# Earlier start of the first node wave after boot, with the root-weight transpose moved to another PSUM bank, and a softmax exponential split into two halves

A Trainium2 kernel in raw Bass, reviewed for correctness before it was run.

## The reference

~~~python
import numpy as np
import jax
import jax.numpy as jnp
def _softmax(x, axis=-1):
    return jax.nn.softmax(x, axis=axis)
def _gelu(x):
    return jax.nn.gelu(x, approximate=True)
def _silu(x):
    return jax.nn.silu(x)
def _sigmoid(x):
    return jax.nn.sigmoid(x)
def _layernorm(x, axis=-1, eps=1e-05):
    m = jnp.mean(x, axis=axis, keepdims=True)
    v = jnp.var(x, axis=axis, keepdims=True)
    return (x - m) / jnp.sqrt(v + eps)
def _scatter_add(tgt, idx, src, axis=0):
    return tgt.at[idx].add(src)
def _segment_sum(src, seg, n):
    return jax.ops.segment_sum(src, seg, n)
kernel_name = 'mk_gnn_preln_d2_gnn_r64_707eb5'
def setup_inputs(seed: int=0):
    np.random.seed(seed)
    _w = jnp.asarray
    def _rec_inputs():
        import jax
        import jax.numpy as jnp
        _gk = jax.random.key(seed)
        x = -0.0005121 + 1.001 * jax.random.normal(jax.random.fold_in(_gk, 1), (100000, 32), jnp.float32)
        src = jax.random.randint(jax.random.fold_in(_gk, 2), (50000,), 0, 100000, jnp.int32)
        dst = jnp.minimum((100000 * jax.random.uniform(jax.random.fold_in(_gk, 3), (50000,)) ** 2.0).astype(jnp.int32), 99999)
        _o = jnp.argsort(dst, stable=True)
        src = src[_o]
        dst = dst[_o]
        edge_attr_2 = jax.random.uniform(jax.random.fold_in(_gk, 11), (50000, 2), jnp.float32, 0.0, 1)
        return (x, src, dst, edge_attr_2)
    x, src, dst, edge_attr_2 = _rec_inputs()
    def _L0_gnn_setup():
        import jax, jax.numpy as jnp
        import numpy as np
        N_NODES = 100000
        N_EDGES = 50000
        IN_CH = 32
        OUT_CH = 32
        DIM = 2
        KSIZE = 3
        def _basis(pseudo):
            p = jnp.clip(pseudo, 0.0, 1.0)
            grid = jnp.linspace(0.0, 1.0, KSIZE, dtype=p.dtype)
            dist = jnp.abs(p[:, :, None] - grid[None, None, :])
            b = jnp.maximum(1.0 - dist * (KSIZE - 1), 0.0)
            basis = jnp.einsum('ea,eb->eab', b[:, 0], b[:, 1])
            return basis.reshape(p.shape[0], -1)
        key = jax.random.key(seed)
        k1, k2, k3, k4, k5, k6 = jax.random.split(key, 6)
        x = jax.random.normal(k1, (N_NODES, IN_CH), dtype=jnp.float32)
        pseudo = jax.random.uniform(k2, (N_EDGES, DIM), dtype=jnp.float32)
        weight = jax.random.normal(k3, (KSIZE * KSIZE, IN_CH, OUT_CH), dtype=jnp.float32) / np.sqrt(IN_CH)
        root_w = jax.random.normal(k4, (OUT_CH, IN_CH), dtype=jnp.float32) / np.sqrt(IN_CH)
        root_b = jax.random.normal(k5, (OUT_CH,), dtype=jnp.float32) * 0.01
        edge_index = jax.random.randint(k6, (2, N_EDGES), 0, N_NODES, dtype=jnp.int64)
        return {'x': x, 'pseudo': pseudo, 'weight': weight, 'root_w': root_w, 'root_b': root_b, 'edge_index': edge_index}
    _L0_gnn_all = _L0_gnn_setup()
    _L0_gnn_in = {k: v for k, v in _L0_gnn_all.items() if k in ('weight', 'root_w', 'root_b')}
    del _L0_gnn_all
    def _L1_gnn_setup():
        import jax, jax.numpy as jnp
        import numpy as np
        H, C = (8, 32)
        N, E = (100000, 25000)
        NEG_SLOPE = 0.2
        LN_EPS = 1e-05
        def layer_norm(x, g, b):
            mu = jnp.mean(x, axis=-1, keepdims=True)
            var = jnp.mean((x - mu) ** 2, axis=-1, keepdims=True)
            return (x - mu) * jax.lax.rsqrt(var + LN_EPS) * g + b
        def gat_conv(x, edge_index, W_gat, att_src, att_dst, bias_gat):
            n = x.shape[0]
            loops = jnp.arange(n, dtype=edge_index.dtype)
            ei = jnp.concatenate([edge_index, jnp.stack([loops, loops])], axis=1)
            src, dst = (ei[0], ei[1])
            xp = (x @ W_gat).reshape(n, H, C)
            a_src = jnp.einsum('nhc,hc->nh', xp, att_src)
            a_dst = jnp.einsum('nhc,hc->nh', xp, att_dst)
            alpha = jax.nn.leaky_relu(a_src[src] + a_dst[dst], NEG_SLOPE)
            m = jax.ops.segment_max(alpha, dst, num_segments=n)
            ea = jnp.exp(alpha - m[dst])
            denom = jax.ops.segment_sum(ea, dst, num_segments=n)
            attn = ea / (denom[dst] + 1e-16)
            msg = xp[src] * attn[..., None]
            out = jax.ops.segment_sum(msg, dst, num_segments=n)
            return out.mean(axis=1) + bias_gat
        key = jax.random.key(seed)
        ks = jax.random.split(key, 8)
        x = jax.random.normal(ks[0], (N, C), dtype=jnp.float32)
        edge_index = jax.random.randint(ks[1], (2, E), 0, N, dtype=jnp.int64)
        s = 1.0 / np.sqrt(C)
        W_gat = jax.random.normal(ks[2], (C, H * C), dtype=jnp.float32) * s
        att_src = jax.random.normal(ks[3], (H, C), dtype=jnp.float32) * s
        att_dst = jax.random.normal(ks[4], (H, C), dtype=jnp.float32) * s
        bias_gat = jnp.zeros((C,), jnp.float32)
        w1 = jax.random.normal(ks[5], (C, 128), dtype=jnp.float32) * s
        b1 = jnp.zeros((128,), jnp.float32)
        w2 = jax.random.normal(ks[6], (128, C), dtype=jnp.float32) / np.sqrt(128)
        b2 = jnp.zeros((C,), jnp.float32)
        g1 = jnp.ones((C,), jnp.float32)
        be1 = jnp.zeros((C,), jnp.float32)
        g2 = jnp.ones((C,), jnp.float32)
        be2 = jnp.zeros((C,), jnp.float32)
        return dict(x=x, edge_index=edge_index, W_gat=W_gat, att_src=att_src, att_dst=att_dst, bias_gat=bias_gat, w1=w1, b1=b1, w2=w2, b2=b2, g1=g1, be1=be1, g2=g2, be2=be2)
    _L1_gnn_all = _L1_gnn_setup()
    _L1_gnn_in = {k: v for k, v in _L1_gnn_all.items() if k in ('W_gat', 'att_src', 'att_dst', 'bias_gat', 'w1', 'b1', 'w2', 'b2', 'g1', 'be1', 'g2', 'be2')}
    del _L1_gnn_all
    return {'x': x, 'src': src, 'dst': dst, 'edge_attr_2': edge_attr_2, 'L0_gnn_weight': _L0_gnn_in['weight'], 'L0_gnn_root_w': _L0_gnn_in['root_w'], 'L0_gnn_root_b': _L0_gnn_in['root_b'], 'L1_gnn_W_gat': _L1_gnn_in['W_gat'], 'L1_gnn_att_src': _L1_gnn_in['att_src'], 'L1_gnn_att_dst': _L1_gnn_in['att_dst'], 'L1_gnn_bias_gat': _L1_gnn_in['bias_gat'], 'L1_gnn_w1': _L1_gnn_in['w1'], 'L1_gnn_b1': _L1_gnn_in['b1'], 'L1_gnn_w2': _L1_gnn_in['w2'], 'L1_gnn_b2': _L1_gnn_in['b2'], 'L1_gnn_g1': _L1_gnn_in['g1'], 'L1_gnn_be1': _L1_gnn_in['be1'], 'L1_gnn_g2': _L1_gnn_in['g2'], 'L1_gnn_be2': _L1_gnn_in['be2']}
def reference(x, src, dst, edge_attr_2, L0_gnn_weight, L0_gnn_root_w, L0_gnn_root_b, L1_gnn_W_gat, L1_gnn_att_src, L1_gnn_att_dst, L1_gnn_bias_gat, L1_gnn_w1, L1_gnn_b1, L1_gnn_w2, L1_gnn_b2, L1_gnn_g1, L1_gnn_be1, L1_gnn_g2, L1_gnn_be2):
    import jax
    import jax.numpy as jnp
    def _L0_gnn_ref(x, pseudo, weight, root_w, root_b, edge_index):
        import jax, jax.numpy as jnp
        import numpy as np
        N_NODES = 100000
        N_EDGES = 50000
        IN_CH = 32
        OUT_CH = 32
        DIM = 2
        KSIZE = 3
        def _basis(pseudo):
            p = jnp.clip(pseudo, 0.0, 1.0)
            grid = jnp.linspace(0.0, 1.0, KSIZE, dtype=p.dtype)
            dist = jnp.abs(p[:, :, None] - grid[None, None, :])
            b = jnp.maximum(1.0 - dist * (KSIZE - 1), 0.0)
            basis = jnp.einsum('ea,eb->eab', b[:, 0], b[:, 1])
            return basis.reshape(p.shape[0], -1)
        row, col = (edge_index[0], edge_index[1])
        basis = _basis(pseudo)
        messages = jnp.einsum('ek,ei,kio->eo', basis, x[row], weight)
        out = jnp.zeros((x.shape[0], weight.shape[2]), dtype=x.dtype).at[col].add(messages)
        degree = jnp.zeros((x.shape[0],), dtype=x.dtype).at[col].add(jnp.ones_like(col, dtype=x.dtype))
        out = out / jnp.maximum(degree, 1.0)[:, None]
        out = out + x @ root_w.T + root_b
        return out
    def _L1_gnn_ref(x, edge_index, W_gat, att_src, att_dst, bias_gat, w1, b1, w2, b2, g1, be1, g2, be2):
        import jax, jax.numpy as jnp
        import numpy as np
        H, C = (8, 32)
        N, E = (100000, 25000)
        NEG_SLOPE = 0.2
        LN_EPS = 1e-05
        def layer_norm(x, g, b):
            mu = jnp.mean(x, axis=-1, keepdims=True)
            var = jnp.mean((x - mu) ** 2, axis=-1, keepdims=True)
            return (x - mu) * jax.lax.rsqrt(var + LN_EPS) * g + b
        def gat_conv(x, edge_index, W_gat, att_src, att_dst, bias_gat):
            n = x.shape[0]
            loops = jnp.arange(n, dtype=edge_index.dtype)
            ei = jnp.concatenate([edge_index, jnp.stack([loops, loops])], axis=1)
            src, dst = (ei[0], ei[1])
            xp = (x @ W_gat).reshape(n, H, C)
            a_src = jnp.einsum('nhc,hc->nh', xp, att_src)
            a_dst = jnp.einsum('nhc,hc->nh', xp, att_dst)
            alpha = jax.nn.leaky_relu(a_src[src] + a_dst[dst], NEG_SLOPE)
            m = jax.ops.segment_max(alpha, dst, num_segments=n)
            ea = jnp.exp(alpha - m[dst])
            denom = jax.ops.segment_sum(ea, dst, num_segments=n)
            attn = ea / (denom[dst] + 1e-16)
            msg = xp[src] * attn[..., None]
            out = jax.ops.segment_sum(msg, dst, num_segments=n)
            return out.mean(axis=1) + bias_gat
        h = gat_conv(x, edge_index, W_gat, att_src, att_dst, bias_gat)
        h = layer_norm(h + x, g1, be1)
        ff = jax.nn.relu(h @ w1 + b1) @ w2 + b2
        return layer_norm(ff + h, g2, be2)
    edge_index = jnp.stack([src, dst])
    h = jnp.maximum(_layernorm(x, axis=-1), 0.0)
    x = x + _L0_gnn_ref(h, edge_attr_2, L0_gnn_weight, L0_gnn_root_w, L0_gnn_root_b, edge_index)
    h = jnp.maximum(_layernorm(x, axis=-1), 0.0)
    x = x + _L1_gnn_ref(h, edge_index, L1_gnn_W_gat, L1_gnn_att_src, L1_gnn_att_dst, L1_gnn_bias_gat, L1_gnn_w1, L1_gnn_b1, L1_gnn_w2, L1_gnn_b2, L1_gnn_g1, L1_gnn_be1, L1_gnn_g2, L1_gnn_be2)
    return x
_drawn_inputs = setup_inputs
def setup_inputs(seed=0):
    import zlib
    import numpy as np
    out = dict(_drawn_inputs(seed))
    spreads = {'L1_gnn_bias_gat': (0.0, 0.1),
     'L1_gnn_b1': (0.0, 0.375),
     'L1_gnn_b2': (0.0, 0.1),
     'L1_gnn_g1': (1.0, 0.2),
     'L1_gnn_be1': (0.0, 0.1),
     'L1_gnn_g2': (1.0, 0.2),
     'L1_gnn_be2': (0.0, 0.1)}
    factors = {'L0_gnn_root_b': 6.909, 'L1_gnn_att_src': 3.348, 'L1_gnn_att_dst': 8.0}
    for name, (base, spread) in spreads.items():
        noise = np.random.default_rng([zlib.crc32(name.encode()), seed]).standard_normal(out[name].shape)
        drawn = base * np.exp(spread * noise) if base else spread * noise
        out[name] = jnp.asarray(drawn.astype(out[name].dtype))
    for name, factor in factors.items():
        out[name] = (out[name] * factor).astype(out[name].dtype)
    return out
~~~

## The kernel before

This version passed the check below.

Parts that the change does not touch are left out, as marked.

~~~python
import concourse.bass as bass
from concourse import mybir
from concourse.alu_op_type import AluOpType as ALU
from contextlib import ExitStack
F32 = mybir.dt.float32
I32 = mybir.dt.int32
ACT = mybir.ActivationFunctionType
AX = mybir.AxisListType
N, E, F, H, HID, KS = 100000, 50000, 32, 8, 128, 9
P = 125
TN = N // P
NB, NJ, CE = 5, 5, 16
SE = NJ * CE
TE = NB * SE
NC = NB * NJ
CN = TN // NC
W = CE * F
G = CE // 4
GF = 4 * F
WT = G * P
EPS = 1e-5
SLOPE = 0.2
DMAS = 16 * CE
N_BOOT = 6 * 4 + 2 + 2 + 2 + 3
UNITS = {"C": 4, "B": 3, "D": 3}
FIRST = {"C": 0, "B": 20, "D": 35}
OUT_DONE = [NB * 32 + 16 * NB * sum(j < n for n in UNITS.values()) for j in range(NJ)]
CREDIT = 4
# ... lines 29 to 45 left out
DIFF_T = (0, 3, 0, 3, 0)
NORMED = (2, 0)
HE = (0, 3, 4, 0, 3)
# ... lines 49 to 59 left out
PER = {name: dict(t=3 * n + (name != "C") * NJ * (3 if name == "B" else 2), c=3 * n + (name != "C") * NJ * 2, f=4 * n,
                  n=3 * n + (name != "C") * NJ, steps=4 * n + {"C": 2 * NJ, "B": 3 * NJ, "D": 3 * NJ + 1}[name])
       for name, n in UNITS.items()}
LOADED = [NB * 16 * (1 + sum(j < n for n in UNITS.values())) for j in range(NJ)]
def gnn_program(nc, x, src, dst, edge_attr, w0, root_w, root_b, w_gat, att_src, att_dst, bias_gat,
                w1, b1, w2, b2, g1, be1, g2, be2, out):
    x1_table = nc.dram_tensor("x1_table", [N + E, F], F32, kind="Internal").ap()
    x1_plain = nc.dram_tensor("x1_plain", [P, TN * F], F32, kind="Internal").ap()
    x1_dst = nc.dram_tensor("x1_dst", [NC, P, W], F32, kind="Internal").ap()
    base_dst = nc.dram_tensor("base_dst", [NC, P, W], F32, kind="Internal").ap()
# ... lines 70 to 74 left out
    with ExitStack() as ctx:
        sb = lambda name, shape, dt=F32: ctx.enter_context(nc.sbuf_tensor(name, shape, dt))
        ps = lambda name: ctx.enter_context(nc.psum_tensor(name, [128, 512], F32))
        sem = lambda name: ctx.enter_context(nc.semaphore(name))
# ... lines 79 to 135 left out
        T = [ps(f"T{i}") for i in range(2)]
        C = [ps(f"C{i}") for i in range(2)]
        V = [ps(f"V{i}") for i in range(4)]
        VE = [V[0], V[1], C[1], T[1]]
# ... lines 140 to 170 left out
        BOOT = 0
        @block.sync
        def _(sp):
# ... lines 174 to 186 left out
            for j in range(NJ):
                sp.dma_start(nodes[0:P, j, :], x_rows[:, j * 2 * W:(j + 1) * 2 * W]).then_inc(nodes_in[j], 16)
            sp.wait_ge(boot_dve, 1)
            ends = dst.rearrange("(c s) -> s c", s=SE)
            load(row_i[0:1, 0:NB * P], ends[0:1, :], ends_in, allow_slow_non_contiguous=True)
# ... lines 192 to 215 left out
            def a_chunk(b, j, more):
# ... lines 217 to 223 left out
                if more:
                    sp.wait_ge(nodes_out[j], (b + 1) * 32)
                    sp.dma_start(nodes[0:P, j, :], x_rows[:, bass.ds((c + NJ) * 2 * W, 2 * W)]).then_inc(nodes_in[j], 16)
            sp.wait_ge(boot_dve, 2)
            with sp.Fori(0, NB - 1) as b:
                for j in range(NJ):
# ... lines 230 to 305 left out
        def _(pool):
            pool.memset(ident[:, :], 0.0).then_inc(boot_pe, 1)
            pool.memset(w0_bd[:, :], 0.0).then_inc(boot_pool, 1)
            pool.memset(root_bd[:, :], 0.0).then_inc(boot_pool, 1)
            pool.memset(w1_q[:, :, :], 0.0).then_inc(boot_pool, 1)
            pool.wait_ge(boot_pe, 1)
            pool.affine_select(out=ident[:, :], in_=ident[:, :], compare_op=ALU.not_equal, fill=1.0, base=0,
                               pattern=[[-1, 128]], channel_multiplier=1).then_inc(boot_pool, 1)
# ... lines 314 to 333 left out
            with pool.Fori(0, NB) as b:
                for j in range(NJ):
                    pool.wait_ge(ring_filled, b * NJ + j + 1)
                    pool.sem_inc(cleared, 1)
                    for s in range(CE):
                        pool.indirect_dma_start(
# ... lines 340 to 362 left out
            with pool.Fori(0, NB) as b:
                for j in range(NJ):
                    pool.wait_ge(ring_filled, NC + b * NJ + j + 1)
                    pool.sem_inc(cleared, 1)
                    for s in range(CE):
                        pool.indirect_dma_start(
                            out=out[:, :], out_offset=bass.IndirectOffsetOnAxis(ap=index_out[0:P, j, s:s + 1], axis=0),
                            in_=ring[0:P, j, s * F:(s + 1) * F], in_offset=None,
                            bounds_check=last_row, oob_is_err=False).then_inc(ring_dma[j], 16)
        @block.tensor
        def _(pe):
            tq, cq, vq, fq = Uses(2), Uses(2), Uses(4), Uses(4)
            mm = nc.tensor.matmul
            pe.sem_inc(ring_used, NJ)
            def transpose(rows, then=None):
                at, bank = tq.next()
                pe.wait_ge(t_done, tq.room)
                for g in range(G):
                    i = nc.tensor.transpose(T[bank][:, g * P:(g + 1) * P], rows[:, g * GF:(g + 1) * GF], ident[0:P, 0:P])
                    i.then_inc(t_ready, 1) if g == G - 1 else None
                return at
            def product(cols_T, right, n=GF, bias=None, t_at=None, frees=None):
                at, bank = cq.next()
                pe.wait_ge(c_done, cq.room)
                if t_at is not None:
                    pe.wait_ge(t_done, t_at + 1 + CREDIT)
                if bias is not None:
                    mm(C[bank][0:P, :], ones[:, 0:P], bias_row[:, bias, :], start=True, stop=True, skip_group_check=True)
                for g in range(G):
                    i = mm(C[bank][0:P, g * n:(g + 1) * n], cols_T[:, g * P:(g + 1) * P], right,
                           start=bias is None, stop=True, skip_group_check=True)
                    if g == 0 and frees is not None:
                        i.then_inc(frees, 1)
                i.then_inc(c_ready, 1)
                return at
            pe.wait_ge(boot_pool, 6)
            pe.wait_ge(boot_dve, 2)
            for m in range(2):
                for q, (lo, hi) in enumerate(((0, 4 * P), (4 * P, NB * P))):
                    mm(V[2 * m + q][0:33, 0:hi - lo], ones[0:1, 0:33], row_s[0:1, m * NB * P + lo:m * NB * P + hi],
                       start=True, stop=True).then_inc(boot_pe, 1)
            pe.wait_ge(boot_dma, 16 * N_BOOT)
            nc.tensor.transpose(T[0][:, 0:GF], root_bd[:, :], ident[:, :]).then_inc(boot_pe, 1)
            pe.wait_ge(boot_dve, 4)
            pe.wait_ge(t_done, CREDIT)
            def hidden(nT, quarters=range(4)):
                for t in quarters:
                    at, bank = fq.next()
                    pe.wait_ge(f_done, fq.room)
                    mm(V[4 - fq.depth + bank][:, 0:WT], w1_q[:, t, :], nT, start=True, stop=True).then_inc(f_ready, 1)
            def back(nT):
                at, bank = cq.next()
                pe.wait_ge(c_done, cq.room)
                mm(C[bank][0:P, :], ones[:, 0:P], bias_row[:, 1, :], start=True, stop=True, skip_group_check=True)
                for g in range(G):
                    mm(C[bank][0:P, g * GF:(g + 1) * GF], nT[:, g * P:(g + 1) * P], center[:, :], start=False, stop=True, skip_group_check=True)
                for t in range(4):
                    pe.wait_ge(f_done, fq.at - 3 + t + 1 + CREDIT)
                    for g in range(G):
                        i = mm(C[bank][0:P, (4 * g + t) * F:(4 * g + t + 1) * F], hid[:, t, g * P:(g + 1) * P], w2_c[:, :],
                               start=False, stop=True, skip_group_check=True)
                i.then_inc(c_ready, 1)
            def to_T(cols_T, right, t_at, bias=None, plus=None):
                at, bank = tq.next()
                pe.wait_ge(t_done, tq.room)
# ... lines 428 to 432 left out
                for g in range(G):
                    i = mm(T[bank][0:P, g * GF:(g + 1) * GF], cols_T[:, g * P:(g + 1) * P], right, start=False, stop=True, skip_group_check=True)
                i.then_inc(t_ready, 1)
            def values(j, g, pieces):
                for q in pieces:
                    at, bank = vq.next()
                    pe.wait_ge(v_done, vq.room)
                    mm(V[bank][0:P, 0:3 * GF], hT[:, HE[j], g * P:(g + 1) * P], w0_bd[:, q * 3 * GF:(q + 1) * 3 * GF],
                       start=True, stop=True).then_inc(v_ready, 1)
            st_t, st = {}, {}
            def a_wave(jx, jh, jv, b):
# ... lines 444 to 459 left out
                def dense(k):
                    if jh is not None:
                        to_T(hT[:, k, :], root_bd[:, :], h[k], plus=nodes[0:P + 1, jh, (k - 1) * W:k * W])
                def weigh(g, *pieces):
                    if jv is not None:
                        if g == 0 and pieces[0] == 0:
                            pe.wait_ge(t_done, old + 1 + CREDIT)
                        values(jv, g, pieces)
                rows_T(0); rows_T(1)
                weigh(0, 0)
                t = center_rows(0)
                weigh(0, 1, 2)
                centred(0, t); dense(1)
                weigh(1, 0)
                rows_T(2)
                weigh(1, 1, 2)
                t = center_rows(1)
                weigh(2, 0)
                centred(1, t); dense(2)
                weigh(2, 1)
                t = center_rows(2)
                weigh(2, 2); weigh(3, 0)
                centred(2, t)
                weigh(3, 1, 2)
                if jh is not None:
                    st_t["h0"] = h[0]
            def a_block(b, first, last=False):
                for w in range(2 if last else NJ):
                    a_wave(None if last else w, None if first and w == 0 or last and w == 1 else (w - 1) % NJ,
                           None if first and w < 2 else (w - 2) % NJ, b)
            tq.restart(); cq.restart()
            a_block(0, True)
            tq.restart(); cq.restart(); vq.restart()
            lag_t, lags = tq.base - st_t["h0"], {k: cq.base - at for k, at in st.items()}
            with pe.Fori(0, NB - 1) as b:
                tq.loop(b, 8 * NJ); cq.loop(b, 3 * NJ); vq.loop(b, 12 * NJ)
                st_t["h0"] = tq.base - lag_t; st.update({k: cq.base - lag for k, lag in lags.items()})
                a_block(b + 1, False)
                tq.end(NB - 1, 8 * NJ); cq.end(NB - 1, 3 * NJ); vq.end(NB - 1, 12 * NJ)
            st_t["h0"] = tq.base - lag_t; st.update({k: cq.base - lag for k, lag in lags.items()})
            a_block(None, False, True)
            st.clear()
            tq.restart()
            for half in (0, 1):
                pe.wait_ge((tails_ready, carry_ready)[half], 1)
                for bb in range(NB):
                    at, bank = tq.next()
                    pe.wait_ge(t_done, tq.room)
                    if half == 0:
                        nc.tensor.transpose(T[bank][0:F + 1, 0:P], tails[0:P, bb * (F + 1):(bb + 1) * (F + 1)], ident[0:P, 0:P]).then_inc(t_ready, 1)
                    else:
                        nc.tensor.transpose(T[bank][0:P, 0:F + 1], a_carry[:, bb * P:(bb + 1) * P], ident[0:F + 1, 0:F + 1]).then_inc(t_ready, 1)
            def wave_products(wave, loaded, gathered):
                t = {}
# ... lines 514 to 535 left out
                if "n3" in wave:
                    back(xT[:, 2, :])
                if "e2" in wave and wave["e2"][0] == "B":
                    to_T(hT[:, 0, :], base_bd[:, :], bias=0, t_at=t["e2"])
                    product(hT[:, 0, :], att_bd[:, :, :].rearrange("f t h -> f (t h)"), n=8 * H)
# ... lines 541 to 570 left out
            for m in (1, 2):
                pe.wait_ge(tails_ready, m + 1)
                for k in range(0, 2 * NB, 4):
                    at, bank = tq.next()
                    pe.wait_ge(t_done, tq.room)
                    for i in range(k, min(k + 4, 2 * NB)):
                        tr = nc.tensor.transpose(T[bank][0:H, (i - k) * P:(i - k + 1) * P], tails[0:P, i * H:(i + 1) * H], ident[0:P, 0:P])
                    tr.then_inc(t_ready, 1)
                at, bank = tq.next()
                pe.wait_ge(t_done, tq.room)
                pe.wait_ge(carry_ready, m + 1)
                for i in range(2 * NB):
                    tr = nc.tensor.transpose(T[bank][0:P, i * H:(i + 1) * H], s_carry[i // NB][:, (i % NB) * P:(i % NB + 1) * P], ident[0:H, 0:H])
                tr.then_inc(t_ready, 1)
            tq.restart(); cq.restart(); vq.restart()
# ... lines 586 to 599 left out
            def e_block(x_block, y_block):
# ... lines 601 to 603 left out
                for j in range(NJ):
                    y2 = y and j > 0
                    if y2:
                        pe.wait_ge(row_ready, y_block * NJ + j)
# ... lines 608 to 614 left out
                    if x: x_values(j, 2)
                    if x and j + 1 < NJ: x_rows(j + 1, x_block * NJ + j + 1)
                    if x: x_values(j, 3)
                    if y2: back(xT[:, 2, :])
# ... lines 619 to 623 left out
                if x:
                    at, bank = tq.next()
                    pe.wait_ge(t_done, tq.room)
                    pe.wait_ge(tails_ready, 1 + 2 + x_block + 1)
                    nc.tensor.transpose(T[bank][:, 0:P], tails[0:P, 0:128], ident[0:P, 0:P]).then_inc(t_ready, 1)
                if y:
                    back(xT[:, 2, :])
                if x:
                    at, bank = tq.next()
                    pe.wait_ge(t_done, tq.room)
                    pe.wait_ge(carry_ready, 1 + 2 + x_block + 1)
                    nc.tensor.transpose(T[bank][0:P, 0:128], carry_row[:, :], ident[:, :]).then_inc(t_ready, 1)
            e_block(0, None)
            tq.restart(); cq.restart(); vq.restart(); fq.restart()
            with pe.Fori(0, NB - 1) as b:
                tq.loop(b, 2 * NJ + 2); cq.loop(b, NJ); vq.loop(b, 8 * NJ); fq.loop(b, 4 * NJ)
                e_block(b + 1, b)
                tq.end(NB - 1, 2 * NJ + 2); cq.end(NB - 1, NJ); vq.end(NB - 1, 8 * NJ); fq.end(NB - 1, 4 * NJ)
            e_block(None, NB - 1)
        @block.scalar
        def _(act):
            tq, cq, fq, nq = Uses(2), Uses(2), Uses(4), Uses()
            act.sem_inc(t_done, CREDIT)
            act.sem_inc(f_done, CREDIT)
            act.wait_ge(boot_dve, 4)
            def evac(to, rows=128, width=WT, func=ACT.Copy, **kw):
                at, bank = tq.next()
                act.wait_ge(t_ready, at + 1)
                nc.scalar.activation(to, T[bank][0:rows, 0:width], func, **kw).then_inc(t_done, 1)
            def square(k, rows=None):
                if rows is None:
                    at, bank = cq.next()
                    act.wait_ge(c_ready, at + 1)
                    rows = C[bank][0:P, :]
                nc.scalar.activation(unit(sq, k), rows, ACT.Square).then_inc(sq_ready, 1)
            def root(k):
                at, _ = nq.next()
                act.wait_ge(var_ready, at + 1)
                nc.scalar.activation(unit(std, k), unit(var, k), ACT.Sqrt, scale=1.0 / F, bias=cols[0:P, 3:4]).then_inc(std_ready, 1)
            def hidden(quarters=range(4)):
                for t in quarters:
                    at, bank = fq.next()
                    act.wait_ge(f_ready, at + 1)
                    nc.scalar.activation(hid[:, t, :], V[4 - fq.depth + bank][:, 0:WT], ACT.Relu, bias=cols[:, 0:1]).then_inc(f_done, 1)
            def affine():
                evac(xT[:, 2, :], func=ACT.Identity, scale=cols[:, 1:2], bias=cols[:, 2:3])
            def a_wave(jx, jh):
# ... lines 671 to 675 left out
                if h:
                    evac(nodes[0:P, jh, W:2 * W], rows=P, width=W)
                    act.wait_ge(t_done, tq.at + 1 + CREDIT)
                    act.sem_inc(nodes_ready, 1)
                if x: root(1); evac(xT[:, 2, :]); square(2)
            def a_block(first, last=False):
                for w in range(2 if last else NJ):
                    a_wave(None if last else w, None if first and w == 0 or last and w == 1 else (w - 1) % NJ)
            a_block(True)
            tq.restart(); cq.restart()
            with act.Fori(0, NB - 1) as b:
                tq.loop(b, 8 * NJ); cq.loop(b, 3 * NJ); nq.loop(b, 3 * NJ)
                a_block(False)
# ... lines 689 to 696 left out
            def wave_block(name, before):
                for wave in waves(name, before):
# ... lines 699 to 710 left out
                    if "e2" in wave:
                        if wave["e2"][0] == "B":
                            evac(nodes[0:P, wave["e2"][1], W:2 * W], rows=P, width=W)
                            act.wait_ge(t_done, tq.at + 1 + CREDIT)
                            act.sem_inc(base_ready, 1)
                        cq.next()
                    if "n3" in wave and "e1" in wave: root(3)
                    elif "n3" in wave: late.append(3)
                    if "e1" in wave: square(0)
            before = None
            for name in "CBD":
                per = PER[name]
                tq.restart(); cq.restart(); fq.restart()
                wave_block(name, before)
                with act.Fori(0, NB - 1) as b:
                    tq.loop(b, per["t"]); cq.loop(b, per["c"]); fq.loop(b, per["f"]); nq.loop(b, per["n"])
                    wave_block(name, name)
                    tq.end(NB - 1, per["t"]); cq.end(NB - 1, per["c"]); fq.end(NB - 1, per["f"]); nq.end(NB - 1, per["n"])
                before = name
            wave_block(None, "D")
            tq.restart()
            for m in range(2):
                if m == 1:
                    act.wait_ge(exp_in, 1)
                    nc.scalar.activation(beta[0:P, :], beta[0:P, :], ACT.Exp).then_inc(exp_ready, 1)
                    nc.scalar.activation(self_logit[0:P, :], self_logit[0:P, :], ACT.Exp, scale=-1.0).then_inc(exp_ready, 1)
                for k in range(0, 2 * NB, 4):
                    n = min(4, 2 * NB - k) * P
                    evac(s_ends[:, 1 + k * P:1 + k * P + n], rows=H, width=n)
                evac(carry[0:P, 0:2 * NB * H], rows=P, width=2 * NB * H)
            tq.restart(); cq.restart(); tq.depth, cq.depth, fq.depth = 1, 1, 2; fq.restart()
            def x_stage(c):
                nc.scalar.activation(stage[0:P, :], diff[0:P, bass.ds(c * W, W)], ACT.Copy).then_inc(stage_ready, 1)
            def e_block(x_block, y_block):
                x, y = x_block is not None, y_block is not None
                if x:
                    x_stage(x_block * NJ)
                    evac(hT[:, DIFF_T[0], :])
                for j in range(NJ):
                    y2, more = y and j > 0, x and j + 1 < NJ
                    if y2: affine()
                    if more: x_stage(x_block * NJ + j + 1)
                    if y:
                        act.wait_ge(sum_ready, y_block * NJ + j + 1)
                        square(2, unit(hrow, 1))
                    if y2: hidden((0, 1))
                    if y2 and j > 1: root(3)
                    if y: root(2)
                    if y2: hidden((2, 3))
# ... lines 760 to 767 left out
            tq.restart(); cq.restart(); fq.restart()
            with act.Fori(0, NB - 1) as b:
                tq.loop(b, 2 * NJ + 2); cq.loop(b, NJ); fq.loop(b, 4 * NJ); nq.loop(b, 2 * NJ)
                e_block(b + 1, b)
# ... lines 772 to 774 left out
        def _(dve):
            v = nc.vector
            steps = Uses()
            R = NB * P
# ... lines 779 to 781 left out
            def step(i):
                at, _ = steps.next()
                i.then_inc(dve_step, 1)
                dve.wait_ge(dve_step, at + 1)
            dve.sem_inc(c_done, CREDIT)
            dve.sem_inc(v_done, CREDIT)
            dve.sem_inc(msgs_done, CREDIT)
            v.memset(cols[:, 3:4], EPS)
            v.memset(bias_row[:, :, :], 0.0)
            v.memset(next_i[:, :], -1).then_inc(boot_dve, 1)
            for a, value in ((ones, 1.0), (gat_bd, 0.0), (center, 0.0), (att_bd, 0.0), (src_bd, 0.0),
                             (stage, 0.0), (cont, 0.0), (cont_next, 0.0), (row_cont, 0.0), (row_pass, 0.0),
# ... lines 794 to 796 left out
            for t in range(4):
                q = slice(t * F, (t + 1) * F)
                i = v.memset(center[q, q], 1.0 / F)
            step(i)
            dve.wait_ge(boot_pool, 6)
            step(v.tensor_tensor(center[:, :], ident[:, :], center[:, :], ALU.subtract))
            dve.wait_ge(ends_in, 64)
            v.tensor_copy(row_s, row_i[0:1, :]).then_inc(boot_dve, 1)
            dve.wait_ge(edges_in, 32)
            u = attr[0:P, :]
            hat = hats[0:P, :].rearrange("p (k t a) -> p a k t", a=2, k=3)
            of = lambda k: hats[0:P, k * 2 * TE:(k + 1) * 2 * TE]
            step(v.tensor_scalar(u, u, 1.0, 0.0, ALU.min, ALU.max))
            v.tensor_scalar(of(0), u, -2.0, 1.0, ALU.mult, ALU.add)
            v.tensor_scalar(of(1), u, 0.5, None, ALU.subtract)
            step(v.tensor_scalar(of(2), u, 1.0, 2.0, ALU.subtract, ALU.mult))
            v.tensor_scalar(of(0), of(0), 0.0, None, ALU.max)
            v.tensor_scalar(of(2), of(2), 1.0, 0.0, ALU.add, ALU.max)
# ... lines 815 to 828 left out
            v.tensor_tensor(blocks(tail), d, d[:, :, SE - 1:SE].to_broadcast([P, NB, SE]), ALU.is_equal)
            nxt, on, spare = hrow[0:P, 0, 0:NB], hrow[0:P, 1, 0:TE], hrow[0:P, 2, 0:TE]
            v.tensor_copy(nxt, next_i[0:P, :])
            step(v.tensor_copy(spare, scatter_to[0:P, :]))
            step(v.tensor_copy(on, cont_next[0:P, :]))
            step(v.tensor_tensor(on.rearrange("p (b s) -> p b s", b=NB)[:, :, SE - 1], d[:, :, SE - 1], nxt, ALU.is_equal))
            step(v.tensor_tensor(spare, spare, dst_f[0:P, :], ALU.subtract))
            step(v.tensor_tensor(spare, spare, on, ALU.mult))
            step(v.tensor_tensor(spare, spare, dst_f[0:P, :], ALU.add))
            v.tensor_copy(scatter_to[0:P, :], spare)
            dve.wait_ge(boot_pe, 5)
            for m in range(2):
                v.tensor_copy(row_f[:, m * NB * P:m * NB * P + 4 * P], V[2 * m][0:33, 0:4 * P])
                i = v.tensor_copy(row_f[:, m * NB * P + 4 * P:(m + 1) * NB * P], V[2 * m + 1][0:33, 0:P])
            step(i)
            v.tensor_tensor(row_cont[:, 1:R], row_f[:, 1:R], row_f[:, R:2 * R - 1], ALU.is_equal)
            step(v.tensor_tensor(whole, row_f[:, 0:R], row_f[:, R:2 * R], ALU.is_equal))
            v.tensor_tensor(row_pass[:, 1:R], row_cont[:, 1:R], whole[:, 0:R - 1], ALU.mult)
            v.tensor_tensor(row_pass_back[:, 0:R - 1], row_cont[:, 1:R], whole[:, 1:R], ALU.mult)
            dve.wait_ge(boot_dma, 16 * N_BOOT)
            dve.wait_ge(boot_pe, 6)
            step(v.tensor_copy(root_bd[:, :], T[0][:, 0:GF]))
            v.memset(var[:, :, :], 0.0).then_inc(boot_dve, 2)
            def spread(k):
                at, _ = nq.next()
                dve.wait_ge(sq_ready, at + 1)
                v.tensor_reduce(unit(var, k), slots(unit(sq, k)), AX.X, ALU.add).then_inc(var_ready, 1)
                return at
            def scale_of(k, at):
                dve.wait_ge(std_ready, at + 1)
                step(v.reciprocal(unit(rstd, k), unit(std, k)))
            def bank_ready():
                at, bank = cq.next()
                dve.wait_ge(c_ready, at + 1)
                return at, C[bank][0:P, :]
            def relu_rows(k, at):
                _, rows = bank_ready()
                scale_of(k, at)
                v.scalar_tensor_tensor(out=slots(unit(hrow, k)), in0=slots(rows), scalar=0.0, in1=wide(unit(rstd, k)),
                                       op0=ALU.max, op1=ALU.mult).then_inc(c_done, 1)
            def rows_over_std(k, at):
                at_c, rows = bank_ready()
                scale_of(k, at)
# ... lines 872 to 881 left out
            def make_weights():
# ... lines 883 to 887 left out
                for t in range(4):
                    q = slice(t * F, (t + 1) * F)
                    v.tensor_copy(att_bd[q, t, :], att_vec[q, :])
                    v.tensor_copy(src_bd[q, t, :], att_vec[q, 0:H])
                mean = hrow[:, 3, H * F:H * F + H]
                step(v.tensor_reduce(mean, heads(gat[:, :]), AX.X, ALU.add))
                step(v.tensor_scalar(mean, mean, 1.0 / F, None, ALU.mult))
                step(v.tensor_tensor(heads(tmp), heads(gat[:, :]), mean.unsqueeze(2).to_broadcast([128, H, F]), ALU.subtract))
                for t in range(4):
                    q = slice(t * F, (t + 1) * F)
                    i = v.tensor_scalar(gat_bd[q, :].rearrange("p (h t o) -> p h t o", h=H, t=4)[:, :, t, :], heads(hrow[q, 3, 0:H * F]),
                                        1.0 / H, None, ALU.mult)
# ... lines 900 to 904 left out
                step(v.tensor_scalar(m1, m1, 1.0 / F, None, ALU.mult))
                v.tensor_tensor(w2_c[:, :], w2_c[:, :], m1.to_broadcast([128, F]), ALU.subtract)
                for k in range(2):
                    m2 = hrow[0:1, 3, 301 + k:302 + k]
                    step(v.tensor_reduce(m2, bias_row[0:1, k, 0:F], AX.X, ALU.add))
                    step(v.tensor_scalar(m2, m2, 1.0 / F, None, ALU.mult))
                    step(v.tensor_tensor(bias_row[0:1, k, 0:F], bias_row[0:1, k, 0:F], m2.to_broadcast([1, F]), ALU.subtract))
                for k in range(2):
                    i = v.tensor_copy(bias_row[0:1, k, F:W].rearrange("p (s f) -> p s f", f=F),
                                      bias_row[0:1, k, 0:F].unsqueeze(1).to_broadcast([1, CE - 1, F]))
            def a_wave(x, cv):
                pending = []
                def products_of(g):
                    rq.next()
                    dve.wait_ge(msgs_done, rq.room)
                    for q in range(3):
                        at, bank = vq.next()
                        dve.wait_ge(v_ready, at + 1)
                        to = (g % 2) * KS * GF + q * 3 * GF
                        v.tensor_tensor(products[0:P, to:to + 3 * GF].rearrange("p (k o) -> p k o", o=F),
                                        V[bank][0:P, 0:3 * GF].rearrange("p (k o) -> p k o", o=F),
# ... lines 926 to 945 left out
                if back: sum_of()
            def a_block(b, first, last=False):
                for w in range(2 if last else NJ):
                    a_wave(not last, None if first and w < 2 else b * NJ + w - 2)
# ... lines 950 to 991 left out
            def logits_dst(c):
# ... lines 993 to 997 left out
                own = heads_of(self_logit)[:, :, now]
                v.tensor_tensor(own, logits[:, 0:H, :], heads_of(beta)[:, :, now], ALU.add).then_inc(c_done, 1)
                dve.wait_ge(c_done, cq.at + 1 + CREDIT)
                step(v.scalar_tensor_tensor(out=own, in0=own, scalar=SLOPE, in1=own, op0=ALU.mult, op1=ALU.max))
# ... lines 1002 to 1011 left out
            def wave_rows(name, b, w, wave):
# ... lines 1013 to 1029 left out
                if "e2" in wave:
# ... lines 1031 to 1033 left out
                    (logits_dst if phase == "B" else logits_src)(c)
                    if phase == "D" and j == NJ - 1:
                        here = bass.ds(b * SE - SE, SE) if name else slice(TE - SE, TE)
                        for h in range(H):
                            i = v.tensor_tensor_scan(heads_of(self_logit)[:, h, here], cont[0:P, here], heads_of(beta)[:, h, here], 0.0, ALU.mult, ALU.max)
                        step(i)
                if "e1" in wave:
# ... lines 1041 to 1075 left out
                for _ in range(0, 2 * NB, 4):
                    at, _ = tq.next()
                dve.wait_ge(t_done, at + 1 + CREDIT)
                v.tensor_tensor(s_in[0], s_ends[:, 0:R], row_cont[0:H, :], ALU.mult)
                v.memset(s_in[1][:, R - 1:R], 0.0)
                step(v.tensor_tensor(s_in[1][:, 0:R - 1], s_ends[:, R + 2:2 * R + 1], row_cont[0:H, 1:R], ALU.mult))
                v.tensor_tensor_scan(s_carry[0], row_pass[0:H, :], s_in[0], 0.0, ALU.mult, op)
                v.tensor_tensor_scan(s_carry[1][:, ::-1], row_pass_back[0:H, ::-1], s_in[1][:, ::-1], 0.0, ALU.mult, op).then_inc(carry_ready, 1)
                at, _ = tq.next()
                dve.wait_ge(t_done, at + 1 + CREDIT)
                for d, mask in enumerate((head, tail)):
                    step(v.tensor_tensor(by(masked), mask[0:P, :].rearrange("p (b s) -> p b s", b=NB).unsqueeze(1).to_broadcast([P, H, NB, SE]),
                                         carry[0:P, 0:2 * NB * H].rearrange("p (d b h) -> p d h b", d=2, h=H)[:, d].unsqueeze(3).to_broadcast([P, H, NB, SE]),
                                         ALU.mult))
                    step(v.tensor_tensor(a[0:P, :], a[0:P, :], masked[0:P, :], op))
            for j in range(4):
                dve.wait_ge(nodes_out[j], OUT_DONE[j])
                dve.wait_ge(ring_saved[j], NB * 32)
            v.memset(s_ends[:, 0:1], 0.0)
            to_segments(self_logit)
            join(self_logit, ALU.max)
            step(v.tensor_tensor(beta[0:P, :], beta[0:P, :], self_logit[0:P, :], ALU.subtract))
            dve.sem_inc(exp_in, 1)
            dve.wait_ge(exp_ready, 2)
            for h in range(H):
                i = v.tensor_tensor_scan(heads_of(denom)[:, h, :], cont[0:P, :], heads_of(beta)[:, h, :], 0.0, ALU.mult, ALU.add)
            step(i)
            to_segments(denom)
            join(denom, ALU.add)
            step(v.scalar_tensor_tensor(out=denom[0:P, :], in0=self_logit[0:P, :], scalar=1e-16, in1=denom[0:P, :], op0=ALU.add, op1=ALU.add))
            step(v.reciprocal(denom[0:P, :], denom[0:P, :]))
            step(v.tensor_tensor(beta[0:P, :], beta[0:P, :], denom[0:P, :], ALU.mult))
            for a in (tails_row, carry_last):
                i = v.memset(a[:, :], 0.0)
            step(i)
            dve.sem_inc(softmax_done, 1)
            tq.restart(); cq.restart(); vq.restart(); tq.depth, cq.depth = 1, 1; rq.restart()
            def x_products(c, g, pending):
                rq.next()
                dve.wait_ge(msgs_done, rq.room)
                for q in range(2):
                    at, bank = vq.next()
                    dve.wait_ge(v_ready, at + 1)
                    to = (g % 2) * H * GF + q * 512
                    v.tensor_tensor(weighted[0:P, to:to + 512].rearrange("p (h t o) -> p h t o", h=4, t=4),
                                    VE[bank][0:P, :].rearrange("p (h t o) -> p h t o", h=4, t=4),
                                    heads_of(beta)[:, 4 * q:4 * q + 4, bass.ds(c * CE + 4 * g, 4)].unsqueeze(3).to_broadcast([P, 4, 4, F]),
                                    ALU.mult).then_inc(v_done, 1)
                pending.append((g, at))
            def x_sum(c, pending):
                g, at = pending.pop(0)
                dve.wait_ge(v_done, at + 1 + CREDIT)
                v.tensor_reduce(diff[0:P, bass.ds(c * W + g * GF, GF)],
                                weighted[0:P, (g % 2) * H * GF:(g % 2 + 1) * H * GF].rearrange("p (h c) -> p c h", h=H),
                                AX.X, ALU.add).then_inc(msgs_done, 1)
            def e_block(x_block, y_block):
# ... lines 1132 to 1145 left out
                def y_finish(j):
# ... lines 1147 to 1150 left out
                    dve.wait_ge(ring_filled, NC + c + 1)
                    dve.sem_inc(rows_used, 1)
                for j in range(NJ):
                    cx = x_block * NJ + j if x else None
                    if y: y_sum(j)
                    if x: x_products(cx, 0, pending)
                    if y and j > 1: spreads["ff"] = spread(3)
                    if y: spreads["sum"] = spread(2)
                    if x: x_products(cx, 1, pending); x_sum(cx, pending)
                    if y: y_norm(j)
                    if x: x_products(cx, 2, pending); x_sum(cx, pending)
                    if y and j > 1: y_finish(j - 2)
                    if x: x_products(cx, 3, pending); x_sum(cx, pending); x_sum(cx, pending)
                if y:
# ... lines 1165 to 1188 left out
            with dve.Fori(0, NB - 1) as b:
                STEPS = 3 + 5 * NJ
# ... lines 1191 to 1195 left out
_INS = ["x", "src", "dst", "edge_attr_2", "L0_gnn_weight", "L0_gnn_root_w", "L0_gnn_root_b", "L1_gnn_W_gat",
        "L1_gnn_att_src", "L1_gnn_att_dst", "L1_gnn_bias_gat", "L1_gnn_w1", "L1_gnn_b1", "L1_gnn_w2", "L1_gnn_b2",
        "L1_gnn_g1", "L1_gnn_be1", "L1_gnn_g2", "L1_gnn_be2"]
def kernel(**inputs):
# ... lines 1200 to 1204 left out
    for name in _INS:
        a = np.ascontiguousarray(inputs[name])
        arrays[f"in_{name}"] = a
        args.append(nc.dram_tensor(f"in_{name}", a.shape, mybir.dt.from_np(a.dtype), kind="ExternalInput").ap())
    out = nc.dram_tensor("out_rows", (N, F), F32, kind="ExternalOutput").ap()
# ... lines 1210 to 1213 left out
~~~

## The change

The boot transpose of `root_bd` moves out of `T[0]` into unused columns of `V[3]`, so TensorE and ScalarE can start the first node wave while VectorE is still finishing its boot work. TensorE now waits for the finished `root_bd` only before wave 1, the first wave that multiplies by it. ScalarE waits only for the early boot constants. In the softmax, the subtraction and the exponential are cut into two halves of four heads each, so that VectorE's denominator scans overlap ScalarE's remaining exponentials.

~~~diff
--- before.py
+++ after.py
@@ -401,10 +401,9 @@
                 for q, (lo, hi) in enumerate(((0, 4 * P), (4 * P, NB * P))):
                     mm(V[2 * m + q][0:33, 0:hi - lo], ones[0:1, 0:33], row_s[0:1, m * NB * P + lo:m * NB * P + hi],
                        start=True, stop=True).then_inc(boot_pe, 1)
             pe.wait_ge(boot_dma, 16 * N_BOOT)
-            nc.tensor.transpose(T[0][:, 0:GF], root_bd[:, :], ident[:, :]).then_inc(boot_pe, 1)
-            pe.wait_ge(boot_dve, 4)
+            nc.tensor.transpose(V[3][:, 256:256 + GF], root_bd[:, :], ident[:, :]).then_inc(boot_pe, 1)
             pe.wait_ge(t_done, CREDIT)
             def hidden(nT, quarters=range(4)):
                 for t in quarters:
                     at, bank = fq.next()
@@ -484,8 +483,10 @@
                 if jh is not None:
                     st_t["h0"] = h[0]
             def a_block(b, first, last=False):
                 for w in range(2 if last else NJ):
+                    if first and w == 1:
+                        pe.wait_ge(boot_dve, 4)
                     a_wave(None if last else w, None if first and w == 0 or last and w == 1 else (w - 1) % NJ,
                            None if first and w < 2 else (w - 2) % NJ, b)
             tq.restart(); cq.restart()
             a_block(0, True)
@@ -644,9 +645,9 @@
         def _(act):
             tq, cq, fq, nq = Uses(2), Uses(2), Uses(4), Uses()
             act.sem_inc(t_done, CREDIT)
             act.sem_inc(f_done, CREDIT)
-            act.wait_ge(boot_dve, 4)
+            act.wait_ge(boot_dve, 2)
             def evac(to, rows=128, width=WT, func=ACT.Copy, **kw):
                 at, bank = tq.next()
                 act.wait_ge(t_ready, at + 1)
                 nc.scalar.activation(to, T[bank][0:rows, 0:width], func, **kw).then_inc(t_done, 1)
@@ -730,10 +731,12 @@
             wave_block(None, "D")
             tq.restart()
             for m in range(2):
                 if m == 1:
-                    act.wait_ge(exp_in, 1)
-                    nc.scalar.activation(beta[0:P, :], beta[0:P, :], ACT.Exp).then_inc(exp_ready, 1)
+                    for k in range(2):
+                        half = beta[0:P, k * H * TE // 2:(k + 1) * H * TE // 2]
+                        act.wait_ge(exp_in, k + 1)
+                        nc.scalar.activation(half, half, ACT.Exp).then_inc(exp_ready, 1)
                     nc.scalar.activation(self_logit[0:P, :], self_logit[0:P, :], ACT.Exp, scale=-1.0).then_inc(exp_ready, 1)
                 for k in range(0, 2 * NB, 4):
                     n = min(4, 2 * NB - k) * P
                     evac(s_ends[:, 1 + k * P:1 + k * P + n], rows=H, width=n)
@@ -846,9 +849,9 @@
             v.tensor_tensor(row_pass[:, 1:R], row_cont[:, 1:R], whole[:, 0:R - 1], ALU.mult)
             v.tensor_tensor(row_pass_back[:, 0:R - 1], row_cont[:, 1:R], whole[:, 1:R], ALU.mult)
             dve.wait_ge(boot_dma, 16 * N_BOOT)
             dve.wait_ge(boot_pe, 6)
-            step(v.tensor_copy(root_bd[:, :], T[0][:, 0:GF]))
+            step(v.tensor_copy(root_bd[:, :], V[3][:, 256:256 + GF]))
             v.memset(var[:, :, :], 0.0).then_inc(boot_dve, 2)
             def spread(k):
                 at, _ = nq.next()
                 dve.wait_ge(sq_ready, at + 1)
@@ -1093,16 +1096,18 @@
                 dve.wait_ge(ring_saved[j], NB * 32)
             v.memset(s_ends[:, 0:1], 0.0)
             to_segments(self_logit)
             join(self_logit, ALU.max)
-            step(v.tensor_tensor(beta[0:P, :], beta[0:P, :], self_logit[0:P, :], ALU.subtract))
-            dve.sem_inc(exp_in, 1)
-            dve.wait_ge(exp_ready, 2)
+            for k in range(2):
+                half = slice(k * H * TE // 2, (k + 1) * H * TE // 2)
+                v.tensor_tensor(beta[0:P, half], beta[0:P, half], self_logit[0:P, half], ALU.subtract).then_inc(exp_in, 1)
             for h in range(H):
+                dve.wait_ge(exp_ready, 1 + h // (H // 2))
                 i = v.tensor_tensor_scan(heads_of(denom)[:, h, :], cont[0:P, :], heads_of(beta)[:, h, :], 0.0, ALU.mult, ALU.add)
             step(i)
             to_segments(denom)
             join(denom, ALU.add)
+            dve.wait_ge(exp_ready, 3)
             step(v.scalar_tensor_tensor(out=denom[0:P, :], in0=self_logit[0:P, :], scalar=1e-16, in1=denom[0:P, :], op0=ALU.add, op1=ALU.add))
             step(v.reciprocal(denom[0:P, :], denom[0:P, :]))
             step(v.tensor_tensor(beta[0:P, :], beta[0:P, :], denom[0:P, :], ALU.mult))
             for a in (tails_row, carry_last):
~~~

## The check

The check is the build for the chip, then a run in the instruction-level simulator with its race detector on. The run must end, and the outputs must be finite and agree with the reference within bounds. The ways it can end:

A. it passes
B. a data race: two accesses to the same memory (SBUF, PSUM or DRAM) that nothing orders, a PSUM bank conflict among them
C. a semaphore race: a wait that different increments can meet, or an increment or clear that is not ordered with a wait and can change what the wait sees
D. deadlock or hang: instructions wait on each other for ever, whether the build finds the cycle, the simulator stops, or the run times out
E. NaN or inf turns up in an output or on the way
F. wrong values: finite, but they differ from the reference by more than the check allows
G. a read of memory that was never written or still holds another tile's data, or an access out of bounds
H. the build refuses the kernel: no space, an operand or instruction that the hardware rules do not allow, or a check of the builder such as low-precision accumulation
I. the chip stops the program with an error

## The review, before the run

**`V[3]` at boot (least trusted).** The bank now holds two things at once. The m=1, q=1 boot matmul writes `V[3][0:33, 0:125]`, and the new transpose writes `V[3][:, 256:384]`. `V[3]` is one [128, 512] fp32 tensor, exactly one 2 KiB bank, and both accesses cover partitions 0 to 32.

VectorE reads the first part with `v.tensor_copy(row_f[...], V[2 * m + 1][0:33, 0:P])`, after `dve.wait_ge(boot_pe, 5)`. Five is the ident memset plus four matmuls. TensorE issues the transpose after `pe.wait_ge(boot_dma, 16 * N_BOOT)` only. No wait on TensorE covers VectorE's copy, and VectorE's wait for 6 comes after the copy. The transpose may therefore land before, during or after that read.

The bytes are disjoint, and a start flag clears bits rather than data, so the values survive. The Trainium skill's PSUM page says, however, that a TensorE write and a VectorE read in one bank and quadrant collide whatever the columns. Before the change, `T[0]` kept the two in different banks. In likely timing the transpose runs well before the copy, since VectorE has long edge-attribute work first. Only luck in timing separates them, and an ordering-based detector would report it.

**`var` on VectorE.** `v.memset(var[:, :, :], 0.0).then_inc(boot_dve, 2)` is followed by `spread(0)`, whose `tensor_reduce` writes `unit(var, 0)` after `dve.wait_ge(sq_ready, at + 1)`. Formerly ScalarE and TensorE both waited for `boot_dve` 4, so `sq_ready` implied that the memset had finished. Now wave 0 reaches `square` with only `boot_dve` 2.

`sq_ready` can thus already be 1 when VectorE arrives, leaving two writes of the same bytes back to back on one engine with no wait between. A `step` in an omitted line could close this; none is shown. Elsewhere the kernel orders even same-engine reuse, as in `dve.wait_ge(msgs_done, rq.room)` before rewriting `products`.

**Constants for wave 0.** `center` and `ones` are finished before the `row_s` copy that brings `boot_dve` to 2. EPS in `cols[:, 3:4]` is set before `boot_dve` 1. `ident` is covered by `boot_pool` 6. These are safe. ScalarE's first writes to `xT` and `sq` now overlap VectorE's boot tail. If omitted lines alias `row_f` or `whole` onto those buffers, that is another race; the excerpt cannot settle it.

**`root_bd`.** It is first multiplied in `dense`, which needs `jh`, so wave 1. `if first and w == 1: pe.wait_ge(boot_dve, 4)` precedes that. VectorE overwrites `root_bd` only after `boot_pe` 6, so the transpose has read it. Safe.

**`V` reuse.** `values` first runs in wave 2, after the wait for 4, so the boot reads of all four V banks are done. Safe.

**Deadlock.** VectorE's boot needs `boot_pe` 6, which TensorE gives before wave 0. TensorE's wait for 4 needs nothing from wave 0. No cycle.

**Softmax halves.** H·TE = 8·400 = 3200, so the halves are 0:1600 and 1600:3200, heads 0–3 and 4–7 if `heads_of` is head-major as its uses suggest. `exp_in` rises to 2 and the waits are 1 and 2. `exp_ready` rises to 3: heads 0–3 wait for 1, heads 4–7 for 2, and the read of `self_logit` waits for 3.

ScalarE overwrites `self_logit` only after `exp_in` 2, so both subtractions have read it. `join(denom, ...)` waits on evacuations that ScalarE issues after its exponentials. Safe.

**Numerics and shapes.** The arithmetic is unchanged. The 128-column fp32 transpose fits the bank, and VectorE reads columns 256:384 only after `boot_pe` 6.

Chances: A 0.29, B 0.62, C 0.02, D 0.02, E 0.01, F 0.01, G 0.01, H 0.01, I 0.01.

Forecast: B

## The result

The version failed with a data race.

~~~text
PsumBankConflict: PSUM bank conflict (core 0): DVE READ(V3) and the earlier PE WRITE(V3) both use PSUM bank 7, partitions 0-31, and nothing orders them: the earlier instruction is PE instruction #5 and engine DVE is only synchronized with PE instructions through #4. Two engines may not access one 2048-byte PSUM bank within the same 32-partition quadrant at the same time, reads included and whether or not their bytes overlap (here partitions 0-127 on PE and 0-32 on DVE): the bank is one single-ported RAM per partition and the hardware does not arbitrate. On trn2 the NEFF runs to completion and NRT reports TRAINIUM_NC_ERROR_TYPE_PSUM_COLLISION (NRT_EXEC_COMPLETED_WITH_ERR, code 1004), a colliding read can return corrupted data and a colliding Activation or DVE write is mostly dropped; measured for every pairing of a PE write, an Activation read or write and a DVE read or write in one block, clean across quadrants and across banks. Order the two with a semaphore wait, or put them on different banks. (neuron-cc's scheduler fences such pairs, in a pass concourse does not run; Tile serializes the accesses to each PSUM bank.)
Prior Instruction I-2455 :  PE Matmult wait:S[boot_dma]>=528 out=[dt.float32@V3_set+256:[[512, 128], [1, 128]]] in=[dt.float32@ident_set:[[128, 128], [1, 128]], dt.float32@root_bd_set:[[128, 128], [1, 128]]] start_tensor_calc=True stop_tensor_calc=True is_transpose=True tile_size=(128, 128) tile_position=(0, 0)  update:S[boot_pe]++1
Current Instruction I-8781 : DVE TensorCopy out=[dt.float32@region1_set+4325:[[12800, 33], [1, 125]]] in=[dt.float32@V3_set:[[512, 33], [1, 125]]]  update:S[dve_step]++1
~~~

## The repair

A later version passed the same check. Against the failing version:

~~~diff
--- before.py
+++ after.py
@@ -393,19 +393,20 @@
                            start=bias is None, stop=True, skip_group_check=True)
                     if g == 0 and frees is not None:
                         i.then_inc(frees, 1)
                 i.then_inc(c_ready, 1)
                 return at
             pe.wait_ge(boot_pool, 6)
             pe.wait_ge(boot_dve, 2)
             for m in range(2):
                 for q, (lo, hi) in enumerate(((0, 4 * P), (4 * P, NB * P))):
-                    mm(V[2 * m + q][0:33, 0:hi - lo], ones[0:1, 0:33], row_s[0:1, m * NB * P + lo:m * NB * P + hi],
+                    to = V[1][0:33, m * 128:m * 128 + P] if q else V[2 * m][0:33, 0:4 * P]
+                    mm(to, ones[0:1, 0:33], row_s[0:1, m * NB * P + lo:m * NB * P + hi],
                        start=True, stop=True).then_inc(boot_pe, 1)
             pe.wait_ge(boot_dma, 16 * N_BOOT)
             nc.tensor.transpose(V[3][:, 256:256 + GF], root_bd[:, :], ident[:, :]).then_inc(boot_pe, 1)
             pe.wait_ge(t_done, CREDIT)
             def hidden(nT, quarters=range(4)):
                 for t in quarters:
                     at, bank = fq.next()
                     pe.wait_ge(f_done, fq.room)
                     mm(V[4 - fq.depth + bank][:, 0:WT], w1_q[:, t, :], nT, start=True, stop=True).then_inc(f_ready, 1)
@@ -836,28 +837,28 @@
             step(v.tensor_copy(on, cont_next[0:P, :]))
             step(v.tensor_tensor(on.rearrange("p (b s) -> p b s", b=NB)[:, :, SE - 1], d[:, :, SE - 1], nxt, ALU.is_equal))
             step(v.tensor_tensor(spare, spare, dst_f[0:P, :], ALU.subtract))
             step(v.tensor_tensor(spare, spare, on, ALU.mult))
             step(v.tensor_tensor(spare, spare, dst_f[0:P, :], ALU.add))
             v.tensor_copy(scatter_to[0:P, :], spare)
             dve.wait_ge(boot_pe, 5)
             for m in range(2):
                 v.tensor_copy(row_f[:, m * NB * P:m * NB * P + 4 * P], V[2 * m][0:33, 0:4 * P])
-                i = v.tensor_copy(row_f[:, m * NB * P + 4 * P:(m + 1) * NB * P], V[2 * m + 1][0:33, 0:P])
+                i = v.tensor_copy(row_f[:, m * NB * P + 4 * P:(m + 1) * NB * P], V[1][0:33, m * 128:m * 128 + P])
             step(i)
             v.tensor_tensor(row_cont[:, 1:R], row_f[:, 1:R], row_f[:, R:2 * R - 1], ALU.is_equal)
             step(v.tensor_tensor(whole, row_f[:, 0:R], row_f[:, R:2 * R], ALU.is_equal))
             v.tensor_tensor(row_pass[:, 1:R], row_cont[:, 1:R], whole[:, 0:R - 1], ALU.mult)
             v.tensor_tensor(row_pass_back[:, 0:R - 1], row_cont[:, 1:R], whole[:, 1:R], ALU.mult)
             dve.wait_ge(boot_dma, 16 * N_BOOT)
             dve.wait_ge(boot_pe, 6)
             step(v.tensor_copy(root_bd[:, :], V[3][:, 256:256 + GF]))
-            v.memset(var[:, :, :], 0.0).then_inc(boot_dve, 2)
+            dve.sem_inc(boot_dve, 2)
             def spread(k):
                 at, _ = nq.next()
                 dve.wait_ge(sq_ready, at + 1)
                 v.tensor_reduce(unit(var, k), slots(unit(sq, k)), AX.X, ALU.add).then_inc(var_ready, 1)
                 return at
             def scale_of(k, at):
                 dve.wait_ge(std_ready, at + 1)
                 step(v.reciprocal(unit(rstd, k), unit(std, k)))
             def bank_ready():
~~~

## Which parts matter

Each of these was run through the same check:

- only the part of the repair at lines 402 to 402 (from `mm(V[2 * m + q][0:33, 0:hi - lo], ones[0:1, 0:33], row_s[0:1, m * NB *`) of the failing version: read memory that it had not written, or went out of bounds ("RuntimeError: Attempt to read data for psum tensor V3 (id: 8) accessed memory that's uninitialized")
- only the part of the repair at lines 845 to 845 (from `i = v.tensor_copy(row_f[:, m * NB * P + 4 * P:(m + 1) * NB * P], V[2 *`) of the failing version: read memory that it had not written, or went out of bounds ("RuntimeError: Attempt to read data for psum tensor V1 (id: 6) accessed memory that's uninitialized")
- only the part of the repair at lines 854 to 854 (from `v.memset(var[:, :, :], 0.0).then_inc(boot_dve, 2)`) of the failing version: failed with a data race, as before
- the repair without its part at lines 402 to 402 (from `mm(V[2 * m + q][0:33, 0:hi - lo], ones[0:1, 0:33], row_s[0:1, m * NB *`) of the failing version: read memory that it had not written, or went out of bounds ("RuntimeError: Attempt to read data for psum tensor V1 (id: 6) accessed memory that's uninitialized")
- the repair without its part at lines 845 to 845 (from `i = v.tensor_copy(row_f[:, m * NB * P + 4 * P:(m + 1) * NB * P], V[2 *`) of the failing version: read memory that it had not written, or went out of bounds ("RuntimeError: Attempt to read data for psum tensor V3 (id: 8) accessed memory that's uninitialized")
- the repair without its part at lines 854 to 854 (from `v.memset(var[:, :, :], 0.0).then_inc(boot_dve, 2)`) of the failing version: failed with a data race ("RaceCondition: Single-core race (core 0) / WRITE(var) without proper synchronization with prior op WRITE(var) which is DVE instruction #64, but this WRITE is only synchronized with DVE instructions through #63. / Prior Instruction I-8792 : DVE Memset out=[dt.float32@var_set:[[64, 128], [1, 64]]] mode=Const constant=0  update:S[boot_dve]+=2")

## Why

**First fault: two uses of one PSUM bank.** The change moved the boot transpose to

`nc.tensor.transpose(V[3][:, 256:256 + GF], root_bd[:, :], ident[:, :]).then_inc(boot_pe, 1)`

`V[3]` already held the m=1, q=1 boot row. VectorE reads that row with `v.tensor_copy(row_f[...], V[2 * m + 1][0:33, 0:P])`.

VectorE's guard is `dve.wait_ge(boot_pe, 5)`. Five is one increment from the `ident` memset plus four from the boot matmuls. The transpose raises `boot_pe` to 6, so VectorE's copy is not ordered after it. In the other direction, between the boot matmuls and the transpose TensorE waits only for `boot_dma` at 16 · 33 = 528, which does not cover VectorE's row copy.

The message says the same. The transpose is PE instruction #5, and VectorE is synchronized "only" through #4. Columns 0–124 and 256–383 do not overlap, but both lie in bank 7, and both touch partitions 0–31. Before the change the transpose went to `T[0]`, another bank.

**Second fault, behind the first.** `v.memset(var[:, :, :], 0.0).then_inc(boot_dve, 2)` raises `boot_dve` to 4, and `spread` later rewrites `unit(var, k)`. Previously TensorE and ScalarE both waited for `boot_dve` 4 before wave 0. The `sq_ready` that `spread` awaits therefore implied that the memset was finished.

The change lowered ScalarE's wait to 2 and moved TensorE's to wave 1, so wave 0 can raise `sq_ready` without the memset. The run without the repair's line 854 part reports this: a `WRITE(var)` unordered with the memset, DVE instruction #64. The later instruction is not printed; `spread`'s `tensor_reduce` is the first writer of `var` that the excerpt shows after the memset.

**The repair.**
- Lines 402 and 845 are two halves of one move. The m=1, q=1 row goes to columns 128–252 of `V[1]`, and VectorE reads it there. Both boot writes to `V[1]` are counted in `boot_pe` 5, and during boot `V[3]` holds only the transpose, which VectorE reads after `boot_pe` 6. The second start flag in `V[1]` clears status bits, not the first row's data. Either half alone reads unwritten PSUM, `V3` or `V1`, so both are needed.
- Line 854 replaces the memset with `dve.sem_inc(boot_dve, 2)`. The first of the two writes is gone. The increment still announces a finished `root_bd`, because `step` has waited for that copy.

Lines 402 and 845 together, and line 854 by itself, each remove an overlap rather than order it. Line 854 alone still failed with a data race as before; the repair without it failed on `var`. Within this repair all three parts are necessary.

**Kept by the repair.** The split exponential with its `exp_in` and `exp_ready` counts, the wait at `first and w == 1`, and ScalarE's wait for `boot_dve` 2 all remain in the version that passed. The last two together expose the `var` race; with the memset gone, the check passes with both in place.

**Not settled.** No run shows whether a TensorE wait for VectorE's row copies before the transpose would also do (not run), nor whether restoring just one of the two `boot_dve` 4 waits would order `var` (not run). What the memset was needed for is not shown; the check passes without it.

## On a chip

The bank conflict can do harm when the two accesses overlap in time: the Trainium skill's PSUM page measures a TensorE write against a VectorE read of one bank and quadrant as `PSUM_COLLISION` with status 1004, and colliding reads mostly return wrong data, here the values copied into `row_f`. Whether they overlap in this kernel depends on timing that nothing shown settles. For the unordered pair of VectorE writes to `var`, nothing shown says whether a chip would go wrong.

## The review in hindsight

The review named the letter and the exact pair. The deciding step was counting what `dve.wait_ge(boot_pe, 5)` covers ("Five is the ident memset plus four matmuls"), and then looking the other way: "No wait on TensorE covers VectorE's copy". It also did not let disjoint columns close the suspicion, and went on to the rule per bank and quadrant.

Its second suspicion, `var`, was real too. It followed the old chain from `boot_dve` 4 to `sq_ready` and saw that the change cut it. The run without the line 854 part confirms an unordered write after that memset.

Its worry about ScalarE's early writes meeting aliased boot buffers was left open. The repaired version keeps that early start and passes, so no such race showed. The softmax counts it called safe also stand in the repaired version.

## What to carry to other kernels

When a PSUM result is moved to free columns of another tensor, list every access by another engine to that whole bank and quadrant, and check that a wait orders each one with the new write; disjoint columns are no defence. Count what the reader's semaphore value includes: a wait for 5 does not cover the instruction that makes it 6. When a start-up wait is lowered or moved later, list every write that the old wait ordered by implication, including same-engine rewrites whose order ran through another engine.
